# A change to a kernel

A Trainium2 kernel in raw Bass. Each change is traced through the code before it is run; then its result is given, and at the end why.

## The inputs

The reference program's inputs, by name, type and shape:

~~~text
L0_attn_x: float32 [4, 512, 256]
L0_attn_Wqkv: float32 [256, 768]
L0_attn_bqkv: float32 [768]
L0_attn_Wout: float32 [256, 256]
L0_attn_bout: float32 [256]
L0_ffn_gate_w: float32 [8, 256]
L0_ffn_gate_b: float32 [8]
L0_ffn_w1: float32 [8, 512, 256]
L0_ffn_b1: float32 [8, 512]
L0_ffn_w2: float32 [8, 256, 256]
L0_ffn_b2: float32 [8, 256]
L1_attn_Wq: float32 [256, 256]
L1_attn_bq: float32 [256]
L1_attn_Wk: float32 [128, 256]
L1_attn_bk: float32 [128]
L1_attn_Wv: float32 [128, 256]
L1_attn_bv: float32 [128]
L1_attn_Wo: float32 [256, 256]
L1_attn_bo: float32 [256]
L1_attn_rand_matrix: float32 [8, 16]
L1_ffn_W1: float32 [1024, 256]
L1_ffn_W2: float32 [256, 1024]
L1_ffn_W3: float32 [1024, 256]
~~~

## The kernel

This version passes the check below. Parts that the changes do not touch are left out, as marked.

~~~python
from contextlib import ExitStack
import numpy as np
import concourse.bass as bass
from concourse import mybir
ALU = mybir.AluOpType
ACT = mybir.ActivationFunctionType
F32 = mybir.dt.float32
F32R = mybir.dt.float32r
U32 = mybir.dt.uint32
I32 = mybir.dt.int32
AX_X = mybir.AxisListType.X
P = 128
BATCH, SEQ, D = 4, 512, 256
TOKENS = BATCH * SEQ
TILES = TOKENS // P
BATCH_P = P // BATCH
BT = SEQ // P
KC = D // P
EPS = 1e-5
E, I = 8, 256
IC = I // P
HID = 1024
HC = HID // P
H, HD = 16, 16
HALF = HD // 2
HKV = 8
# ... lines 27 to 36 left out
def f32(ap):
    return ap.bitcast(F32)
class Shared:
    pass
# ... lines 41 to 50 left out
class Norm:
# ... lines 52 to 59 left out
        self.turned = s("turned")
        self.hi_done = s("hi_done")
        self.lo_done = s("lo_done")
    def slot(self, b):
        return b % self.slots if isinstance(b, int) else 0
    def stats(self, dve, b, x_block):
        nc, g, q = self.nc, self.g, self.slot(b)
        for i in range(BT):
            last = nc.vector.bn_stats(g.bn6[:, q, i, :], x_block(i))
        last.then_inc(self.stats_done, 1)
        dve.wait_ge(self.stats_done, 1)
        dve.wait_ge(self.stats_done, b + 1)
        for i in range(BT):
            last = nc.vector.bn_aggr(g.bn2[:, q, i, :], g.bn6[:, q, i, :])
        last.then_inc(self.var_done, 1)
    def rstd(self, pool, b):
        nc, g, q = self.nc, self.g, self.slot(b)
        pool.wait_ge(self.var_done, b + 1)
        nc.gpsimd.tensor_tensor(g.var_eps[:, q, :], g.bn2[:, q, :, 1], g.eps[:, 0:BT], ALU.add) \
            .then_inc(self.eps_done, 1)
        pool.wait_ge(self.eps_done, b + 1)
        nc.gpsimd.tensor_tensor(g.rstd[:, q, :], g.var_eps[:, q, :], g.neg_half[:, 0:BT], ALU.pow) \
            .then_inc(self.rstd_done, 1)
    def normalise(self, dve, b, x_block):
        nc, g, q = self.nc, self.g, self.slot(b)
        dve.wait_ge(self.rstd_done, b + 1)
        if not isinstance(b, int) or b >= self.slots:
            dve.wait_ge(self.turned, b - self.slots + 1)
        for i in range(BT):
            last = nc.vector.tensor_scalar(g.xn[:, q, i, :], x_block(i), g.bn2[:, q, i, 0:1],
                                           g.rstd[:, q, i:i + 1], ALU.subtract, ALU.mult)
        last.then_inc(self.xn_done, 1)
    def turn(self, pe, b, banks):
        nc, g, q = self.nc, self.g, self.slot(b)
        pe.wait_ge(self.xn_done, b + 1)
        if not isinstance(b, int) or b >= self.slots:
            pe.wait_ge(self.lo_done, b - self.slots + 1)
        for k in range(KC):
            for i in range(BT):
                last = nc.tensor.transpose(g.ps[:, banks + k, i * P:(i + 1) * P],
                                           g.xn[:, q, i, k * P:(k + 1) * P], g.ident[:, :])
        last.then_inc(self.turned, 1)
    def high(self, act, b, banks, xt_hi):
        act.wait_ge(self.turned, b + 1)
        self.nc.scalar.activation(xt_hi, self.g.ps[:, banks:banks + KC, :], ACT.Copy) \
            .then_inc(self.hi_done, 1)
    def low(self, dve, b, banks, xt_hi, xt_lo):
        dve.wait_ge(self.hi_done, b + 1)
        self.nc.vector.tensor_tensor(xt_lo, self.g.ps[:, banks:banks + KC, :], f32(xt_hi),
                                     ALU.subtract).then_inc(self.lo_done, 1)
def program(nc, ins, out):
    with ExitStack() as ctx:
        sb = lambda n, shape, dt=F32: ctx.enter_context(nc.sbuf_tensor(n, shape, dt))
        sem = lambda n: ctx.enter_context(nc.semaphore(n))
        g = Shared()
        g.ps = ctx.enter_context(nc.psum_tensor("ps", [P, 8, 512], F32))
        g.x = sb("x", [P, TILES, D])
        g.turned_dram = [nc.dram_tensor(f"x_turned{n}", (TOKENS, D), F32, kind="Internal").ap() for n in range(2)]
        g.ident = sb("ident", [P, P])
# ... lines 119 to 123 left out
        g.rstd = sb("rstd", [P, BATCH, BT])
# ... lines 125 to 132 left out
        g.row = sb("row", [P, 1])
# ... lines 134 to 146 left out
        one = KC * HID * 4
        ahead = lambda n, q, shape: nc.alloc_sbuf_tensor_at(f"{n}{q % 2}", shape, F32R, offset=nc.sbuf_top - (q + 1) * one)
        g.w3 = [ahead("w3_", q, [P, KC, HID]) for q in (0, 1)]
        g.w2 = [ahead("w2_", q, [P, HC, D]) for q in (2, 3)]
        experts_stage(nc, g, ins, 1, None)
# ... lines 152 to 160 stand in the diff
    return rows.rearrange("(p a) d -> p a d", a=TILES)
def by_heads(rows, b):
    return rows[b * SEQ:(b + 1) * SEQ, :].rearrange("(h q) d -> q h d", h=TILES)
def x_of(g):
    return lambda b: (lambda i: g.x[:, b * BT + i, :])
class Region:
    def __init__(self, nc, ctx, name, size):
        self.nc, self.name = nc, name
        self.base = self.at = nc.sbuf_base
        self.end = self.base + size
        ctx.enter_context(nc.sbuf_tensor(name, [P, size // 4], F32))
    def __call__(self, name, shape, dt=F32):
        tensor = self.nc.alloc_sbuf_tensor_at(f"{self.name}_{name}", shape, dt, offset=self.at)
        self.at += -(-4 * int(np.prod(shape[1:])) // 32) * 32
        assert self.at <= self.end, (self.name, name, self.at - self.end)
        return tensor
    def again(self):
        self.at = self.base
def constants(nc, pool, g, done):
# ... lines 180 to 189 left out
    nc.gpsimd.iota(g.ahead[:, :], [[1, P]], base=0, channel_multiplier=-1, **exact).then_inc(done, 1)
    pool.wait_ge(done, 1)
    nc.gpsimd.tensor_scalar(g.strict[:, :], g.ahead[:, :], 0.0, None, ALU.is_gt)
    nc.gpsimd.tensor_scalar(g.minus_low[:, :], g.row[:, :], float(LO_ROW), -1.0, ALU.is_ge, ALU.mult).then_inc(done, 1)
    pool.wait_ge(done, 2)
    nc.gpsimd.tensor_scalar(g.row_e[:, :], g.minus_low[:, :], float(LO_ROW), None, ALU.mult).then_inc(done, 1)
    pool.wait_ge(done, 3)
    nc.gpsimd.tensor_tensor(g.row_e[:, :], g.row_e[:, :], g.row[:, :], ALU.add).then_inc(done, 1)
def experts_stage(nc, g, ins, which, x_dram):
    with ExitStack() as ctx:
        tag = f"moe{which}"
        sb = lambda n, shape, dt=F32: ctx.enter_context(nc.sbuf_tensor(f"{tag}_{n}", shape, dt))
        sem = Semaphores(nc, ctx, tag)
# ... lines 203 to 209 left out
        iota = sb("iota", [P, E])
# ... lines 211 to 242 left out
        g.xn = wide("xn", [P, BATCH, BT, D])
# ... lines 244 to 248 left out
        xt = [narrow(f"xt{q}", [P, 2, KC, SEQ], F32R) for q in range(2)]
# ... lines 250 to 267 left out
        pool_const, hi_split, lo_split, zeroed = sem("pool_const"), sem("hi_split"), sem("lo_split"), sem("zeroed")
# ... lines 269 to 284 left out
        norm = Norm(nc, sem, g, "norm", BATCH)
# ... lines 286 to 302 left out
        x_block = x_of(g)
        @block.sync
        def _(sp):
            if which == 0:
                for b in range(BATCH):
                    sp.dma_start(g.x[:, b * BT:(b + 1) * BT, :], x_dram[:, b * BT:(b + 1) * BT, :]) \
                        .then_inc(x_here[b], 16)
                    if b == 0:
                        sp.dma_start(g.ident[:, :], ins["ident"]).then_inc(consts, 16)
            sp.dma_start(gate_w[:, :, :], ins["gate_w"]).then_inc(small_here, 16)
            sp.dma_start(gate_b[:, :], ins["gate_b"].rearrange("(a e) -> a e", a=1).partition_broadcast(P)) \
                .then_inc(small_here, 16)
            sp.dma_start(iota[:, :], ins["iota"]).then_inc(small_here, 16)
            sp.wait_ge(zeroed, 1)
            for r in (0, LO_ROW):
                sp.dma_start(b2_src[r:r + E, :], ins["b2"]).then_inc(b2_here, 16)
            sp.dma_start(b1_all[:, :, :], ins["moe"].rearrange("e p n -> p e n")[:, :, REC_W1 + REC_W2:REC]) \
                .then_inc(b1_here, 16)
            def record(e):
                sp.dma_start(f32(w[1][:, e, :]), ins["moe"][e][:, 0:REC_W1 + REC_W2]).then_inc(rec_here[e], 16)
            for e in range(E // 2):
                record(e)
            for b in range(BATCH):
                sp.wait_ge(norm.xn_done, b + 1)
                sp.dma_start(by_tiles(g.xn_dram[:, :], b), g.xn[:, b, :, :]).then_inc(xn_stored, 16)
# ... lines 328 to 334 left out
            if which == 1:
                sp.dma_start(w3_raw[:, :, :], ins["w3"]).then_inc(w3_here, 16)
# ... lines 337 to 345 left out
        def _(pool):
# ... lines 347 to 349 left out
            nc.gpsimd.memset(b2_src[:, :], 0.0).then_inc(zeroed, 1)
# ... lines 351 to 380 left out
        def _(pe):
# ... lines 382 to 438 left out
            def turn(j):
                pe.wait_ge(gathered[j % 2], 32 * (j // 2 + 1))
                for i in range(2):
                    for k in range(KC):
                        last = nc.tensor.transpose(x_bank(j)[:, (i * KC + k) * P:(i * KC + k + 1) * P],
                                                   xs[:, j % 2, i, k * P:(k + 1) * P], g.ident[:, :])
                last.then_inc(x_turned, 1)
# ... lines 446 to 506 left out
        def _(act):
            def high(e):
                act.wait_ge(rec_here[e], 16)
                nc.scalar.activation(w[0][:, e, :], f32(w[1][:, e, :]), ACT.Copy).then_inc(hi_split, 1)
# ... lines 511 to 584 left out
        def _(dve):
            def low(b):
                norm.low(dve, b, 4 + 2 * (b % 2), xt[0][:, b % 2, :, :], xt[1][:, b % 2, :, :])
            def stats(b):
                if which == 0:
                    dve.wait_ge(x_here[b], 16)
                norm.stats(dve, b, x_block(b))
# ... lines 592 to 793 left out
def attention_stage(nc, g, ins):
    with ExitStack() as ctx:
        sb = lambda n, shape, dt=F32: ctx.enter_context(nc.sbuf_tensor(f"att_{n}", shape, dt))
        sem = Semaphores(nc, ctx, "att")
        xn = sb("xn", [P, BT, D])
        xt = [sb(f"xt{q}", [P, KC, SEQ], F32R) for q in range(2)]
        ct = [sb(f"ct{q}", [P, KC, SEQ], F32R) for q in range(2)]
        b_row = sb("b_row", [P, 3 * D], F32R)
        bout = sb("bout", [P, D])
# ... lines 803 to 822 left out
        consts, zeroed, ready, cleared = sem("consts"), sem("zeroed"), sem("ready"), sem("cleared")
# ... lines 824 to 826 left out
        a_done, b_done, rot_done, hi_done, lo_done = (
# ... lines 828 to 833 left out
        ct_ps, chi_done, clo_done, out_ps, x_biased, x_added = (
            sem("ct_ps"), sem("chi_done"), sem("clo_done"), sem("out_ps"), sem("x_biased"), sem("x_added"))
        x_stored, x_turned = sem("x_stored"), sem("x_turned")
        norm = Norm(nc, sem, g, "norm", BATCH)
# ... lines 838 to 847 left out
        def _(sp):
            row = lambda ap: ap.rearrange("(a n) -> a n", a=1)
# ... lines 850 to 866 left out
        def _(pool):
# ... lines 868 to 892 left out
            def low(n):
                pool.wait_ge(hi_done, n + 1)
                b, i = n // BT, n % BT
                halves = rot[:, n % 2, :].rearrange("p (s h d) -> p s h d", s=2, d=HD)
                for s, (stack, hi, lo) in enumerate(((q_stack, 0, 1), (k_stack, 0, 2))):
                    last = nc.gpsimd.tensor_tensor(stack[:, b % 2, i, :, lo * HD:(lo + 1) * HD], halves[:, s, :, :],
                                                   f32(stack[:, b % 2, i, :, hi * HD:(hi + 1) * HD]), ALU.subtract)
                last.then_inc(lo_done, 1)
            def keep_causal(t):
                w, step = t // STEPS, t % STEPS
                pool.wait_ge(exp_done, 2 * t + 2)
                for j in SHIFTED[step]:
                    block = probs[:, w % 3, :, part(j):part(j) + P]
                    last = nc.gpsimd.affine_select(block, block, [[0, 2], [1, P]], ALU.is_ge, 0.0, base=0,
                                                   channel_multiplier=-1)
# ... lines 908 to 1160 left out
        def _(act):
# ... lines 1162 to 1179 left out
            def high(b, i):
                n = 4 * b + i
                act.wait_ge(rot_done, n + 1)
                if b >= 2:
                    act.wait_ge(q2_ps, PAIR * (b - 1))
                halves = rot[:, n % 2, :].rearrange("p (s h d) -> p s h d", s=2, d=HD)
                cols = lambda stack: stack[:, b % 2, i, :, :].rearrange("p h (c d) -> p h c d", d=HD)
                twice = lambda s: halves[:, s, :, :].unsqueeze(2).to_broadcast([P, H, 2, HD])
                nc.scalar.activation(cols(q_stack)[:, :, 0:3:2, :], twice(0), ACT.Copy)
                nc.scalar.activation(cols(k_stack)[:, :, 0:2, :], twice(1), ACT.Copy).then_inc(hi_done, 1)
# ... lines 1190 to 1278 left out
        def _(dve):
            tiles = lambda b: (lambda i: g.x[:, b * BT + i, :])
            def normalise(b):
                dve.wait_ge(norm.rstd_done, b + 1)
                if b:
                    dve.wait_ge(xt_ps, 2 * b)
                for i in range(BT):
                    last = nc.vector.tensor_scalar(xn[:, i, :], g.x[:, b * BT + i, :], g.bn2[:, b, i, 0:1],
                                                   g.rstd[:, b, i:i + 1], ALU.subtract, ALU.mult)
                last.then_inc(xn_done, 1)
# ... lines 1289 to 1292 left out
            def rope_a(n):
                dve.wait_ge(qk_out, n + 1)
                if n >= 2:
                    dve.wait_ge(lo_done, n - 1)
# ... lines 1297 to 1338 left out
            def add(b, half, bank):
# ... lines 1340 to 1342 left out
                nc.vector.tensor_tensor(rows, rows, g.ps[:, bank, :], ALU.add).then_inc(x_added, 1)
# ... lines 1344 to 1346 left out
            nc.vector.scalar_tensor_tensor(out=b_row[:, :], in0=f32(b_hi[:, :]), scalar=g.minus_low[:, :],
                                           in1=b_src[:, :], op0=ALU.mult, op1=ALU.add).then_inc(b_row_done, 1)
# ... lines 1349 to 1412 left out
                normalise_sums(BATCH - 1, i, i)
            low_context(BATCH - 1, 0, 5)
# ... lines 1415 to 1427 stand in the diff
        yhi = sb("yhi", [P, 4, SEQ], F32R)
        ylo = sb("ylo", [P, 4, SEQ], F32R)
# ... lines 1430 to 1438 stand in the diff
        pair = lambda b: 4 + 2 * (b % 2)
        block = ctx.enter_context(nc.Block())
        @block.sync
        def _(sp):
# ... lines 1443 to 1448 stand in the diff
                    sp.wait_ge(x_added, m + 1)
                    tiles = slice(m * BT, (m + 1) * BT)
                    for b in range(BATCH):
                        sp.dma_start(by_heads(rows, b)[:, tiles, :], g.x[b * BATCH_P:(b + 1) * BATCH_P, tiles, :]) \
                            .then_inc(stored, 16)
# ... lines 1454 to 1462 stand in the diff
        @block.tensor
        def _(pe):
            def turn(b):
                if b >= 2:
                    pe.wait_ge(x_added, b - 1)
                norm.turn(pe, b, pair(b))
            def first(n):
# ... lines 1470 to 1472 left out
                if c == 0:
                    pe.wait_ge(norm.lo_done, b + 1)
# ... lines 1475 to 1481 left out
            def second(n):
                b, c = n // HC, n % HC
                pe.wait_ge(ylo_done, n + 1)
                for i in range(BT):
                    o = g.ps[:, pair(b) + i // 2, (i % 2) * D:(i % 2 + 1) * D]
                    at = slice(i * P, (i + 1) * P)
                    for q, (a, w) in enumerate(((yhi, 0), (yhi, 1), (ylo, 0))):
                        last = nc.tensor.matmul(o, a[:, n % 4, at], g.w2[w][:, c, :],
# ... lines 1490 to 1502 stand in the diff
        @block.scalar
        def _(act):
# ... lines 1505 to 1509 left out
            def high(n):
                act.wait_ge(y_done, n + 1)
# ... lines 1512 to 1518 stand in the diff
                if n + 1 < UNITS:
                    sigmoid(n + 1)
                high(n)
                if which == 0 and n == UNITS - HC:
                    act.wait_ge(raw_here, 32)
                    for raw, w in zip(raws, (g.lqkv, g.lout)):
# ... lines 1525 to 1530 stand in the diff
                dve.wait_ge(sig_done, n + 1)
                if n >= 2:
                    dve.wait_ge(y_done, n - 1)
                nc.vector.tensor_tensor(gated[:, n % 2, :], g.ps[:, bank(n, 0), :], sig[:, n % 2, :], ALU.mult) \
# ... lines 1535 to 1541 left out
            def low(n):
                dve.wait_ge(yhi_done, n + 1)
                nc.vector.tensor_tensor(ylo[:, n % 4, :], y[:, n % 2, :], f32(yhi[:, n % 4, :]), ALU.subtract) \
                    .then_inc(ylo_done, 1)
            def add(b):
                dve.wait_ge(second_done, HC * (b + 1))
                for i in range(BT):
                    x = g.x[:, b * BT + i, :]
                    last = nc.vector.scalar_tensor_tensor(
# ... lines 1551 to 1559 stand in the diff
                b, c = n // HC, n % HC
                if n + 1 < UNITS:
                    gate(n + 1)
                low(n)
# ... lines 1564 to 1567 left out
                if c == 1 and b + 1 < BATCH:
                    norm.stats(dve, b + 1, x_block(b + 1))
                if c == 2 and b + 1 < BATCH:
# ... lines 1571 to 1578 stand in the diff
    N2 = QK * ANG
    V0 = 256
    GROUPS = BATCH
    LEAD = 8
    RING = (0, 1, 7)
    TWO_PI = 2.0 * np.pi
    ROUND = 1.5 * 2.0 ** 23
# ... lines 1586 to 1605 stand in the diff
        turns = sb("turns", [P, 2, QKH, HALF])
        whole = sb("whole", [P, 2, QKH, HALF])
        rest = sb("rest", [P, 2, QKH, HALF])
        apart = sb("apart", [P, 3, HKV, H, HALF])
        sums = sb("sums", [P, 2, HKV, H])
# ... lines 1611 to 1620 stand in the diff
        apart_done, sin_done, sin2_done = sem("apart_done"), sem("sin_done"), sem("sin2_done")
# ... lines 1622 to 1628 stand in the diff
        STEPS = range(-LEAD, TILES + 3)
        def front(s):
            n = s + LEAD
            return (n // BT, n % BT) if n // BT < GROUPS else (None, None)
# ... lines 1633 to 1655 stand in the diff
                sp.dma_start(g.x[b * BATCH_P:(b + 1) * BATCH_P, :, :], by_heads(g.turned_dram[1], b)) \
# ... lines 1657 to 1677 stand in the diff
                    pool.wait_ge(turns_done, t - 3)
                nc.gpsimd.tensor_tensor(inv_norm[:, t % 4, :], norm2[:, t % 4, :], g.neg_half[:, 0:QKH], ALU.pow) \
                    .then_inc(inv_done, 1)
            def differences(t):
# ... lines 1682 to 1684 left out
                nc.gpsimd.tensor_tensor(
# ... lines 1686 to 1688 left out
                    ALU.subtract).then_inc(apart_done, 1)
            for s in STEPS:
                gr, a = front(s)
                if is_tile(s + 3):
                    inverse(s + 3)
                if is_tile(s + 2):
# ... lines 1695 to 1705 stand in the diff
                pe.wait_ge(widened, gr + 1)
                if gr:
                    pe.wait_ge(roped, QK * gr)
                for q in range(2):
                    for i in range(BT):
                        last = nc.tensor.transpose(g.ps[:, q, i * P:(i + 1) * P],
                                                   rope_wide[:, q, i, :, :].rearrange("p h d -> p (h d)"), g.ident[:, :])
                last.then_inc(tables_ps, 1)
            def turn(gr):
                pe.wait_ge(tables_done, gr + 1)
                norm.turn(pe, gr, 0)
            def project(gr, c):
                pe.wait_ge(norm.lo_done, gr + 1)
                steps = [(k, a, b) for k in range(KC) for a, b in ((0, 0), (0, 1), (1, 0))]
                for q, (k, a, b) in enumerate(steps):
                    last = nc.tensor.matmul(g.ps[:, RING[c], :], g.lqkv[b][:, k, c * P:(c + 1) * P],
                                            xt[a][:, gr % 2, k, :], start=(q == 0), stop=(q == len(steps) - 1))
                last.then_inc(proj_ps, 1)
            def tile(t):
# ... lines 1725 to 1733 stand in the diff
                out = g.ps[:, bank, V0:V0 + HKV * HD]
                for q, (k, a, b) in enumerate(steps):
                    nc.tensor.matmul(out, xt[a][:, gr % 2, k, at], g.lqkv[b][:, k, QK * P:2 * D],
                                     start=(q == 0), stop=False)
                nc.tensor.matmul(out, one[:, :], v_bias[:, :], start=False, stop=True)
                pe.wait_ge(roped, QK * (gr + 1))
# ... lines 1740 to 1748 left out
            def gather(t):
# ... lines 1750 to 1752 left out
                for k in range(HKV):
                    last = nc.tensor.matmul(g.ps[:, 5 + t % 2, 0:D], g.ident[:, :],
                                            wv_prod[:, t % 2, k, :, :].rearrange("p h d -> p (h d)"),
                                            start=(k == 0), stop=(k == HKV - 1))
                last.then_inc(ctx_ps, 1)
            for s in STEPS:
                gr, a = front(s)
                if is_tile(s + 4):
# ... lines 1761 to 1769 stand in the diff
                    project(gr, 1)
                elif a == 3:
                    project(gr, 2)
            pe.wait_ge(ctx_out, TILES)
            def turn_context(it):
                for k in range(KC):
                    for i in range(BT):
                        row = context[:, it * BT + i, k * (P // HD):(k + 1) * (P // HD), :]
# ... lines 1778 to 1780 left out
            def project_context(it):
                pe.wait_ge(ctx_lo, it + 1)
                if it >= 2:
                    pe.wait_ge(x_added, it - 1)
                for i in range(BT):
# ... lines 1786 to 1792 stand in the diff
            turn_context(1)
            for it in range(BATCH):
# ... lines 1795 to 1804 stand in the diff
                norm.high(act, gr, 0, xt[0][:, gr % 2, :, :])
            def widen(gr):
                if gr:
                    act.wait_ge(tables_ps, gr)
# ... lines 1809 to 1812 left out
                last.then_inc(widened, 1)
            def tables(gr):
                act.wait_ge(tables_ps, gr + 1)
                if gr >= 2:
                    act.wait_ge(roped, QK * (gr - 1))
                nc.scalar.activation(table[:, gr % 2, :, :], g.ps[:, 0:2, :], ACT.Copy).then_inc(tables_done, 1)
            def square(gr, c):
                act.wait_ge(proj_ps, QK * gr + c + 1)
                if gr:
                    act.wait_ge(tile_ps, BT * gr)
                nc.scalar.activation(squares[:, c, :], g.ps[:, RING[c], :], ACT.Square,
                                     bias=bias[:, c:c + 1]).then_inc(squared, 1)
            def values(t):
# ... lines 1826 to 1828 left out
                nc.scalar.activation(v[:, t % 8, :, :].rearrange("p k d -> p (k d)"),
                                     g.ps[:, 2 + t % 3, V0:V0 + HKV * HD], ACT.Copy).then_inc(v_out, 1)
# ... lines 1831 to 1838 left out
            def out_of_psum(t):
                act.wait_ge(ctx_ps, t + 1)
                nc.scalar.activation(context[:, :, t, :],
                                     g.ps[:, 5 + t % 2, 0:D].rearrange("p (h d) -> p h d", d=HD), ACT.Copy,
                                     scale=-2.0 * (H // HKV) / HD).then_inc(ctx_out, 1)
            for s in STEPS:
# ... lines 1845 to 1855 stand in the diff
                    square(gr, 1)
                    square(gr, 2)
# ... lines 1858 to 1862 left out
                    values(s + 4)
            for it in range(BATCH):
# ... lines 1865 to 1872 stand in the diff
                dve.wait_ge(squared, QK * gr + c + 1)
                if gr >= 2:
                    dve.wait_ge(tile_ps, BT * (gr - 1))
                for q, part in enumerate((part_c, part_s)):
# ... lines 1877 to 1886 left out
            def angles(t):
# ... lines 1888 to 1890 left out
                nc.vector.scalar_tensor_tensor(
                    out=turns[:, t % 2, :, :], in0=g.ps[:, 2 + t % 3, 0:N2].rearrange("p (n e) -> p n e", e=HALF),
                    scalar=1.0 / TWO_PI, in1=inv_norm[:, t % 4, :].unsqueeze(2).to_broadcast([P, QKH, HALF]),
                    op0=ALU.mult, op1=ALU.mult).then_inc(turns_done, 1)
            def wholes(t):
# ... lines 1896 to 1898 left out
                nc.vector.tensor_scalar(whole[:, t % 2, :, :], turns[:, t % 2, :, :], ROUND, ROUND,
                                        ALU.add, ALU.subtract).then_inc(whole_done, 1)
            def rests(t):
# ... lines 1902 to 1904 left out
                nc.vector.tensor_tensor(rest[:, t % 2, :, :], turns[:, t % 2, :, :], whole[:, t % 2, :, :],
                                        ALU.subtract).then_inc(rest_done, 1)
# ... lines 1907 to 1912 left out
            def shift(t):
                dve.wait_ge(summed, t + 1)
                flat = sums[:, t % 2, :, :].rearrange("p k h -> p (k h)")
                nc.vector.tensor_scalar(flat, flat, HALF / 2.0, None, ALU.subtract).then_inc(shifted, 1)
            def weigh(t):
# ... lines 1918 to 1920 left out
                nc.vector.tensor_tensor(
                    wv_prod[:, t % 2, :, :, :],
                    sums[:, t % 2, :, :].unsqueeze(3).to_broadcast([P, HKV, H, HD]),
                    v[:, t % 8, :, :].unsqueeze(2).to_broadcast([P, HKV, H, HD]), ALU.mult).then_inc(prod_done, 1)
            for s in STEPS:
# ... lines 1926 to 1931 left out
                    total(s)
                if is_tile(s + 2):
# ... lines 1934 to 1942 stand in the diff
                if is_tile(s + 2):
# ... lines 1944 to 1953 stand in the diff
            def add(it):
                dve.wait_ge(x_biased, it + 1)
                dve.wait_ge(out_ps, it + 1)
                bank = 4 + 2 * (it % 2)
                nc.vector.tensor_tensor(x_block(it), x_block(it),
                                        g.ps[:, bank:bank + 2, :].rearrange("p b (t d) -> p (b t) d", d=D), ALU.add) \
# ... lines 1960 to 1970 stand in the diff
    w1 = a["L0_ffn_w1"].reshape(E, IC, P, 2, KC, P).transpose(0, 5, 4, 1, 3, 2).reshape(E, P, REC_W1)
    w2 = a["L0_ffn_w2"].reshape(E, D, IC, P).transpose(0, 3, 2, 1).reshape(E, P, REC_W2)
# ... lines 1973 to 1999 left out
def kernel(**inputs):
# ... lines 2001 to 2006 left out
    arrays, ins = {}, {}
    for name, a in laid.items():
        arrays[f"in_{name}"] = _np.ascontiguousarray(a)
        ins[name] = nc.dram_tensor(f"in_{name}", a.shape, _mybir.dt.from_np(a.dtype), kind="ExternalInput").ap()
# ... lines 2011 to 2014 left out
~~~

## The check

Each version is built for the chip and then run in the instruction-level simulator with its race detector on. The run must end, and the outputs must be finite and agree with the reference within bounds. A version can fail by a data race, a semaphore race, a deadlock, NaN or inf, wrong values, a read of memory that it has not written, or a refusal by the build. The simulator fills memory that was never written with NaN and refuses most reads of bytes that still belong to an earlier tile. The race detector takes semaphore waits and drains, with what follows from them, as order. Queue order serves between TensorE's matmuls and transposes, except in the row-tile case below; on another engine it does not order a compute instruction's write after an earlier compute instruction's read, whatever the distance. It also counts as data races, when nothing orders them, two engines on one PSUM bank and 32-partition quadrant, reads included; two matmuls from different row tiles of one tiling mode into one bank and quadrant; and two Pool instructions in which different Q7 cores both read or both write the same 16 partitions, the cores being counted from each operand's start partition. A wait on an engine's compute instruction covers its earlier compute instructions. Most reads of SBUF or PSUM bytes last written under another tensor's name are refused, padding included.

## Change 1, to the kernel above

~~~diff
--- before.py
+++ after.py
@@ -152,9 +152,25 @@
         ctx.enter_context(nc.sbuf_tensor("w_space", [P, one], F32, side="right"))
         g.lqkv = upper(ctx, "lqkv", [P, KC, 2 * D])
         g.lout = upper(ctx, "lout", [P, KC, D])
-        hadamard_stage(nc, g, ins, 0, out, None)
-        features_stage(nc, g, ins)
-        hadamard_stage(nc, g, ins, 1, out, sem("stored"))
+        f = Shared()
+        f.xn = sb("xn", [P, 2, BT, D])
+        f.xt = [sb(f"xt{q}", [P, 2, KC, SEQ], F32R) for q in range(2)]
+        f.bias = sb("bias", [P, 3])
+        f.v_bias = sb("v_bias", [1, HKV * HD])
+        f.one = sb("one", [1, P])
+        f.bout = sb("lbout", [P, D])
+        f.rope = [sb(f"rope{q}", [P, TILES, HD]) for q in range(2)]
+        f.rope_wide = sb("rope_wide", [P, 2, BT, P // HD, HD])
+        f.table = sb("table", [P, 2, 2, SEQ])
+        f.between = sb("between", [P, 2, P // HD])
+        f.head_ones = sb("head_ones", [P, P // HD])
+        f.rand_blocks = sb("rand_blocks", [P, 2, P // HD * HALF])
+        f.norm = Norm(nc, sem, g, "fea_norm", 2)
+        f.next_norm = Norm(nc, sem, g, "had1_norm", 2)
+        f.widened, f.tables_ps, f.tables_done = sem("widened"), sem("tables_ps"), sem("tables_done")
+        hadamard_stage(nc, g, ins, 0, out, None, f)
+        features_stage(nc, g, ins, f)
+        hadamard_stage(nc, g, ins, 1, out, sem("stored"), f)
 def by_tiles(rows, b):
     return rows.rearrange("(t p) d -> p t d", p=P)[:, b * BT:(b + 1) * BT, :]
 def by_sixteens(rows):
@@ -1415,13 +1431,12 @@
             low_context(BATCH - 1, 1, 6)
             add(BATCH - 1, 0, 0)
             add(BATCH - 1, 1, 1)
-def hadamard_stage(nc, g, ins, which, out, stored):
+def hadamard_stage(nc, g, ins, which, out, stored, f):
     with ExitStack() as ctx:
         tag = f"had{which}"
         sb = lambda n, shape, dt=F32: ctx.enter_context(nc.sbuf_tensor(f"{tag}_{n}", shape, dt))
         sem = Semaphores(nc, ctx, tag)
-        g.xn = sb("xn", [P, 2, BT, D])
-        xt = [sb(f"xt{q}", [P, 2, KC, SEQ], F32R) for q in range(2)]
+        g.xn, xt = f.xn, f.xt
         sig = sb("sig", [P, 2, SEQ])
         gated = sb("gated", [P, 2, SEQ])
         y = sb("y", [P, 2, SEQ])
@@ -1430,9 +1445,12 @@
         if which == 0:
             raws = [sb("lqkv_raw", [P, KC, 2 * D]), sb("lout_raw", [P, KC, D])]
         raw_here, raw_hi = sem("raw_here"), sem("raw_hi")
+        rope_here, bias_here, blocks_here = sem("rope_here"), sem("bias_here"), sem("blocks_here")
+        zeroed, ones_done = sem("zeroed"), sem("ones_done")
         both_ps, sig_done, gate_done, y_done = sem("both_ps"), sem("sig_done"), sem("gate_done"), sem("y_done")
         yhi_done, ylo_done, second_done, x_added = sem("yhi_done"), sem("ylo_done"), sem("second_done"), sem("x_added")
-        norm = Norm(nc, sem, g, "norm", 2)
+        norm = Norm(nc, sem, g, "norm", 2) if which == 0 else f.next_norm
+        BLOCKS = P // HD
         UNITS = HC * BATCH
         x_block = x_of(g)
         bank = lambda n, half: 2 * (n % 2) + half
@@ -1443,6 +1461,23 @@
             if which == 0:
                 for raw, name in zip(raws, ("lqkv", "lout")):
                     sp.dma_start(raw[:, :, :], ins[name]).then_inc(raw_here, 16)
+                sp.dma_start(f.rope[0][:, :, :], ins["rope_c16"]).then_inc(rope_here, 16)
+                sp.dma_start(f.rope[1][:, :, :], ins["rope_s16"]).then_inc(rope_here, 16)
+                sp.dma_start(f.bias[:, :], ins["lbias"][0:3 * P].rearrange("(c p) -> p c", p=P),
+                             allow_slow_non_contiguous=True).then_inc(bias_here, 16)
+                sp.dma_start(f.v_bias[:, :], ins["lbias"][3 * P:2 * D].rearrange("(a n) -> a n", a=1)) \
+                    .then_inc(bias_here, 16)
+                sp.dma_start(f.bout[:, :], ins["lbout"].rearrange("(a n) -> a n", a=1).partition_broadcast(P)) \
+                    .then_inc(bias_here, 16)
+                sp.wait_ge(zeroed, 1)
+                for n in range(BLOCKS):
+                    to = slice(n * HALF, (n + 1) * HALF)
+                    sp.dma_start(f.rand_blocks[n * HD:(n + 1) * HD, 0, to], ins["rand"]).then_inc(blocks_here, 16)
+                    sp.dma_start(f.rand_blocks[n * HD:n * HD + HALF, 1, to], ins["rand"][HALF:HD, :]) \
+                        .then_inc(blocks_here, 16)
+                    sp.dma_start(f.rand_blocks[n * HD + HALF:(n + 1) * HD, 1, to], ins["rand"][0:HALF, :]) \
+                        .then_inc(blocks_here, 16)
+                sp.wait_ge(bias_here, 16 * 3)
             if which == 1:
                 rows = out.rearrange("b s d -> (b s) d")
                 for m in range(BATCH):
@@ -1454,9 +1489,27 @@
                 sp.wait_ge(stored, 16 * BATCH * BATCH)
         @block.gpsimd
         def _(pool):
-            for b in range(BATCH):
-                norm.rstd(pool, b)
+            if which == 1:
+                for b in range(1, BATCH):
+                    norm.rstd(pool, b)
             if which == 0:
+                norm.rstd(pool, 0)
+                nc.gpsimd.memset(f.one[:, :], 1.0)
+                nc.gpsimd.memset(f.rand_blocks[:, :, :], 0.0).then_inc(zeroed, 1)
+                nc.gpsimd.iota(f.between[:, 0, :], [[HD, BLOCKS]], base=0, channel_multiplier=-1,
+                               allow_small_or_imprecise_dtypes=True).then_inc(ones_done, 1)
+                pool.wait_ge(ones_done, 1)
+                nc.gpsimd.tensor_scalar(f.between[:, 1, :], f.between[:, 0, :], 0.0, None, ALU.is_le)
+                nc.gpsimd.tensor_scalar(f.head_ones[:, :], f.between[:, 0, :], -float(HD), None, ALU.is_gt) \
+                    .then_inc(ones_done, 1)
+                pool.wait_ge(ones_done, 2)
+                nc.gpsimd.tensor_tensor(f.head_ones[:, :], f.head_ones[:, :], f.between[:, 1, :], ALU.mult)
+                norm.rstd(pool, 1)
+                pool.wait_ge(blocks_here, 16 * 3 * BLOCKS)
+                nc.gpsimd.tensor_scalar(f.rand_blocks[:, 1, :], f.rand_blocks[:, 1, :], -1.0, None, ALU.mult)
+                norm.rstd(pool, 2)
+                norm.rstd(pool, 3)
+                f.norm.rstd(pool, 0)
                 for n, (raw, w) in enumerate(zip(raws, (g.lqkv, g.lout))):
                     pool.wait_ge(raw_hi, n + 1)
                     nc.gpsimd.tensor_tensor(w[1][:, :, :], raw[:, :, :], f32(w[0][:, :, :]), ALU.subtract)
@@ -1490,13 +1543,29 @@
                                                 start=(c == 0 and q == 0 and i % 2 == 0),
                                                 stop=(c == HC - 1 and q == 2), skip_group_check=True)
                 last.then_inc(second_done, 1)
-            turn(0)
+            def turn_ahead():
+                pe.wait_ge(x_added, BATCH - 1)
+                f.norm.turn(pe, 0, pair(BATCH))
+            def turn_tables():
+                pe.wait_ge(f.widened, 1)
+                pe.wait_ge(f.norm.lo_done, 1)
+                for q in range(2):
+                    for i in range(BT):
+                        last = nc.tensor.transpose(g.ps[:, pair(BATCH) + q, i * P:(i + 1) * P],
+                                                   f.rope_wide[:, q, i, :, :].rearrange("p h d -> p (h d)"), g.ident[:, :])
+                last.then_inc(f.tables_ps, 1)
+            if which == 0:
+                turn(0)
             first(0)
             first(1)
             for n in range(UNITS):
                 b, c = n // HC, n % HC
                 if c == 3 and b + 1 < BATCH:
                     turn(b + 1)
+                elif c == 3 and which == 0:
+                    turn_ahead()
+                elif c == 5 and b + 1 == BATCH and which == 0:
+                    turn_tables()
                 if n + 2 < UNITS:
                     first(n + 2)
                 second(n)
@@ -1512,7 +1581,8 @@
                 if n >= 4:
                     act.wait_ge(second_done, n - 3)
                 nc.scalar.activation(yhi[:, n % 4, :], y[:, n % 2, :], ACT.Copy).then_inc(yhi_done, 1)
-            norm.high(act, 0, pair(0), xt[0][:, 0, :, :])
+            if which == 0:
+                norm.high(act, 0, pair(0), xt[0][:, 0, :, :])
             sigmoid(0)
             for n in range(UNITS):
                 b, c = n // HC, n % HC
@@ -1525,6 +1595,19 @@
                         nc.scalar.activation(w[0][:, :, :], raw[:, :, :], ACT.Copy).then_inc(raw_hi, 1)
                 if c == 3 and b + 1 < BATCH:
                     norm.high(act, b + 1, pair(b + 1), xt[0][:, (b + 1) % 2, :, :])
+                elif c == 3 and which == 0:
+                    f.norm.high(act, 0, pair(BATCH), xt[0][:, 0, :, :])
+                elif c == 4 and b + 1 == BATCH and which == 0:
+                    act.wait_ge(rope_here, 32)
+                    for q in range(2):
+                        last = nc.scalar.activation(
+                            f.rope_wide[:, q, :, :, :],
+                            f.rope[q][:, 0:BT, :].unsqueeze(2).to_broadcast([P, BT, BLOCKS, HD]), ACT.Copy)
+                    last.then_inc(f.widened, 1)
+                elif c == 6 and b + 1 == BATCH and which == 0:
+                    act.wait_ge(f.tables_ps, 1)
+                    nc.scalar.activation(f.table[:, 0, :, :], g.ps[:, pair(BATCH):pair(BATCH) + 2, :], ACT.Copy) \
+                        .then_inc(f.tables_done, 1)
         @block.vector
         def _(dve):
             def gate(n):
@@ -1551,9 +1634,10 @@
                         out=x, in0=g.ps[:, pair(b) + i // 2, (i % 2) * D:(i % 2 + 1) * D], scalar=0.5, in1=x,
                         op0=ALU.mult, op1=ALU.add)
                 last.then_inc(x_added, 1)
-            norm.stats(dve, 0, x_block(0))
-            norm.normalise(dve, 0, x_block(0))
-            norm.low(dve, 0, pair(0), xt[0][:, 0, :, :], xt[1][:, 0, :, :])
+            if which == 0:
+                norm.stats(dve, 0, x_block(0))
+                norm.normalise(dve, 0, x_block(0))
+                norm.low(dve, 0, pair(0), xt[0][:, 0, :, :], xt[1][:, 0, :, :])
             gate(0)
             product(0)
             for n in range(UNITS):
@@ -1571,8 +1655,17 @@
                     norm.normalise(dve, b + 1, x_block(b + 1))
                 if c == 4 and b + 1 < BATCH:
                     norm.low(dve, b + 1, pair(b + 1), xt[0][:, (b + 1) % 2, :, :], xt[1][:, (b + 1) % 2, :, :])
+                if which == 0 and b + 1 == BATCH:
+                    if c == 1:
+                        dve.wait_ge(x_added, 1)
+                        f.norm.stats(dve, 0, x_block(0))
+                    elif c == 2:
+                        dve.wait_ge(norm.turned, BATCH - 1)
+                        f.norm.normalise(dve, 0, x_block(0))
+                    elif c == 4:
+                        f.norm.low(dve, 0, pair(BATCH), xt[0][:, 0, :, :], xt[1][:, 0, :, :])
             add(BATCH - 1)
-def features_stage(nc, g, ins):
+def features_stage(nc, g, ins, f):
     QK = 3
     QKH = H + HKV
     ANG = P // HD * HALF
@@ -1586,20 +1679,14 @@
     with ExitStack() as ctx:
         sb = lambda n, shape, dt=F32: ctx.enter_context(nc.sbuf_tensor(f"fea_{n}", shape, dt))
         sem = Semaphores(nc, ctx, "fea")
-        g.xn = sb("xn", [P, 2, BT, D])
-        xt = [sb(f"xt{q}", [P, 2, KC, SEQ], F32R) for q in range(2)]
-        bias = sb("bias", [P, QK])
-        v_bias = sb("v_bias", [1, HKV * HD])
-        one = sb("one", [1, P])
-        bout = sb("bout", [P, D])
-        rope = [sb(f"rope{q}", [P, TILES, HD]) for q in range(2)]
-        rope_wide = sb("rope_wide", [P, 2, BT, P // HD, HD])
-        table = sb("table", [P, 2, 2, SEQ])
-        between = sb("between", [P, 2, P // HD])
-        head_ones = sb("head_ones", [P, P // HD])
-        rand_blocks = sb("rand_blocks", [P, 2, ANG])
-        part_c = sb("part_c", [P, 2, QK, SEQ])
-        part_s = sb("part_s", [P, 2, QK, SEQ])
+        g.xn, xt = f.xn, f.xt
+        bias, v_bias, one, bout = f.bias, f.v_bias, f.one, f.bout
+        rope, rope_wide, table, head_ones, rand_blocks = f.rope, f.rope_wide, f.table, f.head_ones, f.rand_blocks
+        parts = Region(nc, ctx, "fea_parts", 24576)
+        part_c = parts("part_c", [P, 2, QK, SEQ])
+        part_s = parts("part_s", [P, 2, QK, SEQ])
+        parts.again()
+        ct = [parts(f"ct{q}", [P, 2, KC, SEQ], F32R) for q in range(2)]
         squares = sb("squares", [P, QK, SEQ])
         norm2 = sb("norm2", [P, 4, QKH])
         inv_norm = sb("inv_norm", [P, 4, QKH])
@@ -1611,10 +1698,7 @@
         v = sb("v", [P, 8, HKV, HD])
         wv_prod = sb("wv_prod", [P, 2, HKV, H, HD])
         context = sb("context", [P, H, TILES, HD])
-        blocks_here, bout_here = sem("blocks_here"), sem("bout_here")
-        bias_here, rope_here, zeroed = sem("bias_here"), sem("rope_here"), sem("zeroed")
-        ones_done, negated = sem("ones_done"), sem("negated")
-        widened, tables_ps, tables_done = sem("widened"), sem("tables_ps"), sem("tables_done")
+        widened, tables_ps, tables_done = f.widened, f.tables_ps, f.tables_done
         proj_ps, roped, squared = sem("proj_ps"), sem("roped"), sem("squared")
         tile_ps, clamped, inv_done, v_out = sem("tile_ps"), sem("clamped"), sem("inv_done"), sem("v_out")
         turns_done, whole_done, rest_done = sem("turns_done"), sem("whole_done"), sem("rest_done")
@@ -1622,7 +1706,7 @@
         summed, shifted, prod_done, ctx_ps, ctx_out = sem("summed"), sem("shifted"), sem("prod_done"), sem("ctx_ps"), sem("ctx_out")
         x_stored, x_turned, x_biased, x_added = sem("x_stored"), sem("x_turned"), sem("x_biased"), sem("x_added")
         ctx_turned, ctx_hi, ctx_lo, out_ps = sem("ctx_turned"), sem("ctx_hi"), sem("ctx_lo"), sem("out_ps")
-        norm = Norm(nc, sem, g, "norm", 2)
+        norm, next_norm = f.norm, f.next_norm
         x_tile = lambda it: (lambda i: g.x[:, it * BT + i, :])
         x_block = lambda it: g.x[:, it * BT:(it + 1) * BT, :]
         is_tile = lambda t: 0 <= t < TILES
@@ -1633,23 +1717,7 @@
         block = ctx.enter_context(nc.Block())
         @block.sync
         def _(sp):
-            sp.dma_start(rope[0][:, :, :], ins["rope_c16"]).then_inc(rope_here, 16)
-            sp.dma_start(rope[1][:, :, :], ins["rope_s16"]).then_inc(rope_here, 16)
-            sp.dma_start(bias[:, :], ins["lbias"][0:QK * P].rearrange("(c p) -> p c", p=P),
-                         allow_slow_non_contiguous=True).then_inc(bias_here, 16)
-            sp.dma_start(v_bias[:, :], ins["lbias"][QK * P:2 * D].rearrange("(a n) -> a n", a=1)) \
-                .then_inc(blocks_here, 16)
-            sp.wait_ge(zeroed, 1)
-            for n in range(P // HD):
-                to = slice(n * HALF, (n + 1) * HALF)
-                sp.dma_start(rand_blocks[n * HD:(n + 1) * HD, 0, to], ins["rand"]).then_inc(blocks_here, 16)
-                sp.dma_start(rand_blocks[n * HD:n * HD + HALF, 1, to], ins["rand"][HALF:HD, :]) \
-                    .then_inc(blocks_here, 16)
-                sp.dma_start(rand_blocks[n * HD + HALF:(n + 1) * HD, 1, to], ins["rand"][0:HALF, :]) \
-                    .then_inc(blocks_here, 16)
             sp.dma_start(by_sixteens(g.turned_dram[1]), g.x[:, :, :]).then_inc(x_stored, 16)
-            row = ins["lbout"].rearrange("(a n) -> a n", a=1).partition_broadcast(P)
-            sp.dma_start(bout[:, :], row).then_inc(bout_here, 16)
             sp.wait_ge(norm.xn_done, GROUPS)
             sp.wait_ge(x_stored, 16)
             for b in range(BATCH):
@@ -1657,21 +1725,6 @@
                     .then_inc(x_turned, 16)
         @block.gpsimd
         def _(pool):
-            nc.gpsimd.memset(one[:, :], 1.0)
-            nc.gpsimd.memset(rand_blocks[:, :, :], 0.0).then_inc(zeroed, 1)
-            nc.gpsimd.iota(between[:, 0, :], [[HD, P // HD]], base=0, channel_multiplier=-1,
-                           allow_small_or_imprecise_dtypes=True).then_inc(ones_done, 1)
-            pool.wait_ge(ones_done, 1)
-            nc.gpsimd.tensor_scalar(between[:, 1, :], between[:, 0, :], 0.0, None, ALU.is_le)
-            nc.gpsimd.tensor_scalar(head_ones[:, :], between[:, 0, :], -float(HD), None, ALU.is_gt) \
-                .then_inc(ones_done, 1)
-            pool.wait_ge(ones_done, 2)
-            nc.gpsimd.tensor_tensor(head_ones[:, :], head_ones[:, :], between[:, 1, :], ALU.mult) \
-                .then_inc(ones_done, 1)
-            norm.rstd(pool, 0)
-            pool.wait_ge(blocks_here, 16 * (1 + 3 * (P // HD)))
-            nc.gpsimd.tensor_scalar(rand_blocks[:, 1, :], rand_blocks[:, 1, :], -1.0, None, ALU.mult) \
-                .then_inc(negated, 1)
             def inverse(t):
                 pool.wait_ge(clamped, t + 1)
                 if t >= 4:
@@ -1695,11 +1748,11 @@
                     differences(s + 2)
                 if a == 0 and gr:
                     norm.rstd(pool, gr)
-            pool.wait_ge(bout_here, 16)
             pool.wait_ge(x_turned, 16 * BATCH)
             for it in range(BATCH):
                 nc.gpsimd.tensor_tensor(x_block(it), x_block(it), bout[:, :].unsqueeze(1).to_broadcast([P, BT, D]),
                                         ALU.add).then_inc(x_biased, 1)
+            next_norm.rstd(pool, 0)
         @block.tensor
         def _(pe):
             def turn_tables(gr):
@@ -1725,9 +1778,6 @@
                 gr, i = t // BT, t % BT
                 at = slice(i * P, (i + 1) * P)
                 bank = 2 + t % 3
-                if t == 0:
-                    pe.wait_ge(ones_done, 3)
-                    pe.wait_ge(negated, 1)
                 if t >= 3:
                     pe.wait_ge(turns_done, t - 2)
                 steps = [(k, a, b) for k in range(KC) for a, b in ((0, 0), (0, 1), (1, 0))]
@@ -1761,9 +1811,9 @@
                     tile(s + 4)
                 if is_tile(s - 1):
                     gather(s - 1)
-                if a == 0:
+                if a == 0 and gr:
                     turn_tables(gr)
-                elif a == 1:
+                elif a == 1 and gr:
                     turn(gr)
                 elif a == 2:
                     project(gr, 0)
@@ -1786,7 +1836,7 @@
                     steps = [(k, a, b) for k in range(KC) for a, b in ((0, 0), (0, 1), (1, 0))]
                     for q, (k, a, b) in enumerate(steps):
                         last = nc.tensor.matmul(g.ps[:, 4 + 2 * (it % 2) + i // 2, (i % 2) * D:(i % 2 + 1) * D],
-                                                xt[a][:, it % 2, k, i * P:(i + 1) * P], g.lout[b][:, k, :],
+                                                ct[a][:, it % 2, k, i * P:(i + 1) * P], g.lout[b][:, k, :],
                                                 start=(q == 0), stop=(q == len(steps) - 1))
                 last.then_inc(out_ps, 1)
             turn_context(0)
@@ -1795,10 +1845,9 @@
                 project_context(it)
                 if it + 2 < BATCH:
                     turn_context(it + 2)
+            next_norm.turn(pe, 0, 0)
         @block.scalar
         def _(act):
-            act.wait_ge(rope_here, 32)
-            act.wait_ge(bias_here, 16)
             def high(gr):
                 if gr >= 2:
                     act.wait_ge(tile_ps, BT * (gr - 1))
@@ -1845,11 +1894,11 @@
                 gr, a = front(s)
                 if is_tile(s + 1):
                     half_sines(s + 1)
-                if a == 0:
+                if a == 0 and gr:
                     widen(gr)
-                elif a == 1:
+                elif a == 1 and gr:
                     tables(gr)
-                elif a == 2:
+                elif a == 2 and gr:
                     high(gr)
                 elif a == 3:
                     square(gr, 0)
@@ -1865,8 +1914,9 @@
                 act.wait_ge(ctx_turned, it + 1)
                 if it >= 2:
                     act.wait_ge(out_ps, it - 1)
-                nc.scalar.activation(xt[0][:, it % 2, :, :], g.ps[:, 2 * (it % 2):2 * (it % 2) + KC, :], ACT.Copy) \
+                nc.scalar.activation(ct[0][:, it % 2, :, :], g.ps[:, 2 * (it % 2):2 * (it % 2) + KC, :], ACT.Copy) \
                     .then_inc(ctx_hi, 1)
+            next_norm.high(act, 0, 0, xt[0][:, 0, :, :])
         @block.vector
         def _(dve):
             def rotate(gr, c):
@@ -1934,9 +1984,9 @@
                     wholes(s + 2)
                 if is_tile(s):
                     shift(s)
-                if a == 1:
+                if a == 1 and gr:
                     norm.normalise(dve, gr, x_tile(gr))
-                elif a == 2:
+                elif a == 2 and gr:
                     norm.low(dve, gr, 0, xt[0][:, gr % 2, :, :], xt[1][:, gr % 2, :, :])
                 elif a == 3:
                     rotate(gr, 0)
@@ -1944,10 +1994,8 @@
                     rests(s + 2)
                 if is_tile(s):
                     weigh(s)
-                if a == 0:
+                if a == 0 and gr:
                     norm.stats(dve, gr, x_tile(gr))
-                    if gr == 0:
-                        dve.wait_ge(bias_here, 16)
                 elif a == 3:
                     rotate(gr, 1)
                     rotate(gr, 2)
@@ -1960,11 +2008,17 @@
                     .then_inc(x_added, 1)
             for it in range(BATCH):
                 dve.wait_ge(ctx_hi, it + 1)
-                nc.vector.tensor_tensor(xt[1][:, it % 2, :, :], g.ps[:, 2 * (it % 2):2 * (it % 2) + KC, :],
-                                        f32(xt[0][:, it % 2, :, :]), ALU.subtract).then_inc(ctx_lo, 1)
+                nc.vector.tensor_tensor(ct[1][:, it % 2, :, :], g.ps[:, 2 * (it % 2):2 * (it % 2) + KC, :],
+                                        f32(ct[0][:, it % 2, :, :]), ALU.subtract).then_inc(ctx_lo, 1)
                 if it:
                     add(it - 1)
+                if it == 2:
+                    dve.wait_ge(x_added, 1)
+                    next_norm.stats(dve, 0, x_tile(0))
+            dve.wait_ge(norm.turned, GROUPS)
+            next_norm.normalise(dve, 0, x_tile(0))
             add(BATCH - 1)
+            next_norm.low(dve, 0, 0, xt[0][:, 0, :, :], xt[1][:, 0, :, :])
 def _laid_out(a):
     c = np.ascontiguousarray
     chunked = lambda w: c(w.reshape(-1, P, w.shape[-1]).transpose(1, 0, 2))
~~~

### Trace

1. Hunks in order.
- `program`: new outer tensors `f.*`, two outer `Norm`s with 2 slots, semaphores `widened`, `tables_ps`, `tables_done`.
- Hadamard head: `g.xn, xt = f.xn, f.xt`; new semaphores; stage 1 takes `f.next_norm`.
- Hadamard SP: rope, bias, v_bias, bout and rand_blocks loads moved in.
- Hadamard Pool: constants, the negation, `f.norm.rstd(pool, 0)`; stage 1 starts at b=1.
- Hadamard PE: `turn_ahead`, `turn_tables` on banks 4 and 5.
- Hadamard ACT: early high, widen, table copy. DVE: early stats, normalise, low.
- Features: `part_c`/`part_s` overlaid by `ct` in a `Region`; group 0 front removed; waits on `ones_done`, `negated`, `bias_here`, `rope_here` removed; batch 0 normalisation for the next stage at the end.

2. Space. The f tensors: xn 8192, xt 16384, bias 12 (32 if padded), v_bias 512, one 512, bout 1024, rope 2048, rope_wide 4096, table 8192, between 64, head_ones 32, rand_blocks 512, about 41600 bytes. Stage 0 held 24576 of these already, so it grows by about 17 KB. Its other printed tensors are sig, gated, y at 4096 each, yhi and ylo at 8192 each, raws 6144: 34816. Some 76 KB stand beside x (16 KB) and the weights (about 60 KB), well under 208 KiB. The features stage holds nearly the same set as before, as `ct` sits inside 24576 bytes: part_c and part_s take 12288 each, ct takes 2 x 8192 = 16384. The Region assertion holds.

3. Loads. Are all DMA bytes landed before use in the next stage? SP waits `bias_here` at 16 * 3 for three DMAs. ACT waits `rope_here` 32 for two. Pool waits `blocks_here` at 16 * 3 * 8 = 384 for 24 DMAs. Every wait is the whole total, so it does not matter that, as the Trainium skill warns, two DMAs in flight on one semaphore can fill each other's count (DMA: Bandwidth & Descriptors). The readers in features come after the Block ends, the same border over which g.x and g.lqkv pass; its body is library code, not printed.

4. Pool constants. memset(rand_blocks) increments `zeroed`, SP waits before the loads, Pool waits before the in-place negation. iota is followed by `ones_done` 1, the two compares by 2, then the product. All start at partition 0, so the Q7 cores match. The old `ones_done` 3 and `negated` 1 protected readers in the same Block; those readers are now a Block later.

5. Pool order and deadlock. rstd(0), constants, rstd(1), wait for blocks, rstd(2), rstd(3), f.norm.rstd(0), then the raws. SP waits only for `zeroed` before blocks, so nothing circles. The raws wait `raw_hi`, from ACT at n = 24. ACT there waits only loads. Nothing before needs the raw low parts within this Block's front.

6. f.norm.stats at b=3, c=1 (n=25). It writes bn6 and bn2 slot 0, last used by norm batch 2. Is a DVE write over an earlier DVE read unordered? normalise(2) waited `rstd_done` 3, which follows aggr(2) and so the bn6 read. The bn2 read of normalise(2) precedes xn_done 3, then turned 3, hi_done 3, which norm.low(2) awaited on DVE at n=12. Both are ordered by waits. The read of x block 0 has `dve.wait_ge(x_added, 1)`. Pool's writes of var_eps and rstd slot 0 wait f.norm var_done 1, downstream of the same facts.

7. f.norm.normalise at n=26. It writes xn slot 0, last read by turn(2). `dve.wait_ge(norm.turned, BATCH - 1)` means 3, that is turns 0, 1, 2. Slot 0 is free; slot 1, of batch 3, is not touched.

8. turn_ahead at n=27. pair(4) = 4, banks 4 and 5, last read by add(2); `x_added` 3 covers it. Batch 3's second products use banks 6 and 7, first uses 0 to 3. f.norm.high writes xt[0] slot 0; its readers were first(16..23), issued by n=21 on PE, and PE matmuls complete in program order, so f turned 1 covers them. norm.low(2) also read that slot on DVE, but first(16) awaited lo_done 3, so that chain closes. xt[1] slot 0 is written by DVE after hi_done 1, which follows the same turned.

9. turn_tables at n=29. It rewrites banks 4 and 5 after `f.norm.lo_done` 1, and low itself waited for high, so both readers are done. `widened` 1 comes from ACT at n=28. ACT at n=30 waits `tables_ps` 1. Can these waits circle? PE before n=29 has issued first(30), enough for ACT's sigmoid(29) and (30). ACT at n=27 waits turned from PE n=27, which needs DVE n=26 and add(2). Whether add(2) has come early enough is in lines 1564 to 1567, left out; the printed turn(3) at n=19 needs add(1) at the same distance, so turn_ahead asks the same phase of the loop. No cycle appears.

10. Features, group 0. Table slot 0, xt slot 0 and lo_done 1 are ready, so project(0, 0) proceeds. For group 1: widen(1) waits tables_ps 1 (had), turn_tables(1) waits widened 2 and roped 3, tables(1) waits tables_ps 2, turn(1) waits tables_done 2, project(1) waits lo_done 2. The counts continue. The last: xn_done GROUPS = 4 is 1 + 3, which SP awaits before overwriting g.x. Guards `a == 0 and gr` with gr None are false, and group 0's a=2 in the ACT chain falls to no branch.

11. ct over part_c and part_s. The first ACT write waits `ctx_turned` 1, a PE transpose issued after every tile matmul, and PE had waited `roped` for the DVE writes. DVE writes ct[1] after ctx_hi. Each ct slot is fully written before project_context reads it, waiting ctx_lo. Could stale names be read? Per slot the write is [2, 512] whole, so no.

12. next_norm at the end of features. stats at it=2 follows add(1) and `x_added` 1, so tile 0 holds add(0); bn slot 0 was last batch 2, ordered as in step 6. normalise waits norm.turned 4 = 1 + 3. Pool's rstd comes after the four bias additions, which need only x_turned. DVE stands before add(3), but no one needed for rstd waits on add(3): project_context(3) waits x_added 2, from add(1). No deadlock.

13. next turn on banks 0 and 1: last held ctx 2, read by ACT and DVE; project_context(3) awaited ctx_lo 4, covering both. DVE's add(3) is on banks 6 and 7. xt[0] slot 0: readers of group 2 were PE, earlier in order, and DVE's norm.low(2), which project(2, 0) awaited by lo_done 3; the context no longer uses xt.

14. Stage 1. first(0) waits next_norm lo_done 1, met. Pool does rstd 1 to 3, DVE stats(1) at c=1, and normalise(2) waits turned 1, already counted. turn(2) waits lo_done 1 and x_added 1. second(0) opens banks 4 and 5 with start on i even, as each bank needs under the Trainium skill's PSUM page. x batch 0 was normalised before stage 1 alters it, as needed.

15. Left open: the body of Norm.__init__, clashes among unprinted outer names, and the Block's end. Nothing printed contradicts them. The riskiest new access is the early write of xn slot 0 at n=26, closed by `dve.wait_ge(norm.turned, BATCH - 1)`; next is turn_ahead into banks 4 and 5, closed by `pe.wait_ge(x_added, BATCH - 1)`. No fault was found, so a pass is the forecast.

Verdict before the run: it passes the check (chance of passing: 84 in 100).

### Result

The version passed the check. It also gave the right result on a Trainium2 chip.

## Why change 1 passed

A near version read memory that it had not written, or went out of bounds:

~~~text
RuntimeError: Attempt to read data for sbuf tensor fea_xt0 (id: 203) accessed memory that's potentially conflicting with
  - had0_xt0 (line 1435, 
~~~

From that version to this one:

~~~diff
--- before.py
+++ after.py
@@ -154,4 +154,6 @@
         g.lout = upper(ctx, "lout", [P, KC, D])
         f = Shared()
+        f.xn = sb("xn", [P, 2, BT, D])
+        f.xt = [sb(f"xt{q}", [P, 2, KC, SEQ], F32R) for q in range(2)]
         f.bias = sb("bias", [P, 3])
         f.v_bias = sb("v_bias", [1, HKV * HD])
@@ -1435,6 +1437,5 @@
         sb = lambda n, shape, dt=F32: ctx.enter_context(nc.sbuf_tensor(f"{tag}_{n}", shape, dt))
         sem = Semaphores(nc, ctx, tag)
-        g.xn = sb("xn", [P, 2, BT, D])
-        xt = [sb(f"xt{q}", [P, 2, KC, SEQ], F32R) for q in range(2)]
+        g.xn, xt = f.xn, f.xt
         sig = sb("sig", [P, 2, SEQ])
         gated = sb("gated", [P, 2, SEQ])
@@ -1679,6 +1680,5 @@
         sb = lambda n, shape, dt=F32: ctx.enter_context(nc.sbuf_tensor(f"fea_{n}", shape, dt))
         sem = Semaphores(nc, ctx, "fea")
-        g.xn = sb("xn", [P, 2, BT, D])
-        xt = [sb(f"xt{q}", [P, 2, KC, SEQ], F32R) for q in range(2)]
+        g.xn, xt = f.xn, f.xt
         bias, v_bias, one, bout = f.bias, f.v_bias, f.one, f.bout
         rope, rope_wide, table, head_ones, rand_blocks = f.rope, f.rope_wide, f.table, f.head_ones, f.rand_blocks
~~~

The change moves group 0's front end into the previous stage. There `f.norm.high(act, 0, pair(BATCH), xt[0][:, 0, :, :])` and the matching `f.norm.low` fill slot 0. Features skips both for group 0 (`elif a == 2 and gr:`), yet `project(gr, c)` reads `xt[a][:, gr % 2, k, :]` there.

The bytes therefore cross a stage border. They stay right because both stages use `g.xn, xt = f.xn, f.xt`, allocated once in `program`. The check states the rule: most reads of bytes last written under another tensor's name are refused. In the near version each stage made its own `xt`, so the early work wrote `had0_xt0`. The message reports a read of `fea_xt0` in conflict with `had0_xt0`. The reader is likely `project(0, 0)`, as the message names no instruction.

Before the change each stage filled its own `xt` before reading it. The same sharing carries `next_norm`'s batch 0 into Hadamard stage 1.

Reuse inside the shared slots is ordered too. `dve.wait_ge(norm.turned, BATCH - 1)` waits for turns 0, 1 and 2 before slot 0 of `xn` is rewritten. `pe.wait_ge(x_added, BATCH - 1)` frees banks 4 and 5 after `add(2)`. What removing either wait would do was not run.

The trace in hindsight. The forecast was right. Steps 6 to 9 and 12 to 13 decided it by closing the reuse of statistics slots, `xn`, `xt` and the banks with named waits. Step 10 took "xt slot 0" as ready by its counts. It did not ask under which name the bytes had been written, the point on which the near version failed; step 11 put that question only to `ct`. Step 1 had quoted the line that answers it. Step 9 rested the place of `add(2)` on left-out lines and on the phase of `turn(3)`. Step 3 rested on the Block's end, and step 15 left `Norm.__init__` and outer name clashes open. The pass settles these for the check, and the chip run gave the right result.

To carry over. When work for a later stage is moved into an earlier one, check each SBUF or PSUM buffer it leaves behind: the later stage should read it through the same allocation, since most reads under another tensor's name are refused, as well as find its semaphore counts met.
